# A change to a kernel

A Trainium2 kernel in raw Bass. Each change is traced through the code before it is run; then its result is given, and at the end why.

## The inputs

The reference program's inputs, by name, type and shape:

~~~text
L0_attn_x: float32 [4, 1024, 128]
L0_attn_W_in: float32 [128, 512]
L0_attn_conv_w: float32 [256, 4]
L0_attn_conv_b: float32 [256]
L0_attn_W_xproj: float32 [256, 40]
L0_attn_W_dt: float32 [8, 256]
L0_attn_b_dt: float32 [256]
L0_attn_A_log: float32 [256, 16]
L0_attn_D: float32 [256]
L0_attn_W_out: float32 [256, 128]
L0_ffn_wg: float32 [128, 8]
L0_ffn_w1: float32 [8, 128, 512]
L0_ffn_b1: float32 [8, 512]
L0_ffn_w2: float32 [8, 512, 128]
L0_ffn_b2: float32 [8, 128]
L1_attn_Wq: float32 [128, 128]
L1_attn_Wk: float32 [128, 128]
L1_attn_Wv: float32 [128, 128]
L1_attn_Wo: float32 [128, 128]
L1_attn_Wf1: float32 [128, 8]
L1_attn_Wf2: float32 [8, 128]
L1_attn_Wg1: float32 [128, 8]
L1_attn_Wg2: float32 [8, 128]
L1_attn_norm_weight: float32 [128]
L1_ffn_phi_w: float32 [2048, 128]
L1_ffn_phi_b: float32 [2048]
L1_ffn_expert_w: float32 [64, 128, 128]
L1_ffn_expert_b: float32 [64, 128]
~~~

## The kernel

This version passes the check below. Parts that the changes do not touch are left out, as marked.

~~~python
from contextlib import ExitStack
import numpy as np
import concourse.bass as bass
from concourse import mybir
F32 = mybir.dt.float32
BF16 = mybir.dt.bfloat16
U32 = mybir.dt.uint32
ALU = mybir.AluOpType
ACT = mybir.ActivationFunctionType
AX = mybir.AxisListType.X
P = 128
CHUNK = 512
EPS = 1e-5
LOWEST = -3.0e38
BATCH, TIME, D = 4, 1024, 128
TOKENS = BATCH * TIME
TILES = TOKENS // P
PER_BATCH = TIME // P
HALVES = TIME // CHUNK
CHUNKS = TOKENS // CHUNK
PER_CHUNK = CHUNK // P
E, K, H = 8, 2, 512
HB = H // P
CAP = K * (TOKENS // E)
SLOTS = E * CAP
ROW = D + 1
EC = CAP // CHUNK
FAR = float(1 << 20)
DI, DS, DCONV, RANK = 256, 16, 4, 8
DT = DI // P
CONV_PAD = DCONV - 1
# ... lines 32 to 39 left out
HW = SOFT // 2
GROUP = 4
PUT = 8
ENGINES = 5
KEPT = (0, 2, 3, 5)
GROUPS = BATCH * DT
SCANS = GROUPS * DS
# ... lines 47 to 52 stand in the diff
            return ctx.enter_context(nc.sbuf_tensor(name, shape, dt))
        sems = {}
        def sem(name):
            if name not in sems:
                sems[name] = ctx.enter_context(nc.semaphore(name))
            return sems[name]
        def ds(start, size):
            return bass.ds(start, size)
# ... lines 61 to 64 left out
        X = sb("X", [P, TILES, D])
        XN = sb("XN", [P, TILES, ROW])
        XT = sb("XT", [P, BATCH, CONV_PAD + TIME])
        ps = ctx.enter_context(nc.psum_tensor("ps", [P, 8, CHUNK], F32))
        loads = [[], []]
        def resident(name, shape, src, dt=F32):
# ... lines 71 to 75 left out
        rev = resident("rev", [P, E], a["k_rev"])
        row_id = resident("row_id", [P, TILES], a["k_row_id"])
        wg = resident("wg", [P, E], a["L0_ffn_wg"])
# ... lines 79 to 98 left out
        Wf2 = resident("Wf2", [HD, D], a["L1_attn_Wf2"])
        Wg2 = resident("Wg2", [HD, D], a["L1_attn_Wg2"])
        norm_w = resident("norm_w", [P, 1], a["h_norm_w"])
        head_mean = resident("head_mean", [P, P], a["k_head_mean"])
        tri = sb("tri", [P, P], BF16)
        identb = sb("identb", [P, P], BF16)
# ... lines 105 to 111 stand in the diff
        W_bc3 = sb("W_bc3", [P, DT, 96 + RANK])
        A_neg = sb("A_neg", [P, DT, DS])
        phi_b3 = sb("phi_b3", [P, SOFT], BF16)
        row128 = sb("row128", [P, P], BF16)
        stats = sb("stats", [P, TILES, 6])
        ln_s = sb("ln_s", [P, 9, TILES])
        stage = sb("stage", [P, HALVES, CHUNK])
# ... lines 119 to 138 left out
        cut = Cut()
        cut.at = ARENA - 6 * P
# ... lines 141 to 143 left out
        tri_f = cut([P])
# ... lines 145 to 148 left out
        cut = Cut()
        w1s = cut([2, H])
        w2s = cut([2, HB, D])
        dtile = cut([EC, PER_CHUNK, ROW])
        dT = stage
        hT = cut([EC, HB, CHUNK])
        yo = cut([YR, PER_CHUNK, D])
        yg = cut([TILES, K, D])
        g8 = [cut([TILES, E]) for _ in range(3)]
        g1 = [cut([TILES]) for _ in range(10)]
        mask = cut([K, TILES * E], BF16)
        run = [cut([K * TILES * E]) for _ in range(3)]
        g64 = [cut([K * TILES]) for _ in range(8)]
# ... lines 162 to 168 stand in the diff
        cut = Cut()
        uc = cut([DT, BATCH, TIME])
        zs = cut([DT, BATCH, TIME])
        delta = XN[:, :, :].rearrange("p a b -> p (a b)")[:, 0:BATCH * TIME]
        delta2 = cut([BATCH * TIME])
        BCs = cut([TOKENS], BF16)
        pre = cut.at
# ... lines 176 to 178 left out
        cut.at = pre
# ... lines 180 to 183 left out
        cut.at = pre
# ... lines 185 to 191 left out
        cut = Cut()
# ... lines 193 to 205 left out
        cut = Cut()
# ... lines 207 to 218 left out
        cut.at = combine_at
        Ec_odd = cut([ST, CHUNK])
        Ec = [cut([ST, CHUNK]), Ec_odd]
        cut.at = NEXP * D
# ... lines 223 to 226 left out
        cut.at = slots_at
# ... lines 228 to 240 left out
        def pbank(i, n=1):
            return ps[:, i, :] if n == 1 else ps[:, i:i + n, :].rearrange("p a b -> p (a b)")
        def over(t, n):
            return t.unsqueeze(2).to_broadcast([t.shape[0], t.shape[1], n])
# ... lines 245 to 252 left out
        def stage_end(eng, k):
            eng.drain().then_inc(sem("stage"), 1)
            eng.wait_ge(sem("stage"), ENGINES * k)
        def hold(eng, s, value):
            eng.wait_ge(s, value)
            if not isinstance(value, int):
                eng.nop(nofuse=True)
        def tap(d, h, j):
            return u_pad[:, d, CHUNK * h + j:CHUNK * (h + 1) + j]
        class Chain:
            def __init__(self, eng, name):
                self.eng, self.sem, self.n = eng, sem(name), 0
            def __call__(self, ins):
                self.n += 1
# ... lines 267 to 272 stand in the diff
        @block.sync
        def _(sp_):
            for b in range(BATCH):
                sp_.dma_start(X[:, PER_BATCH * b:PER_BATCH * (b + 1), :],
                              a["L0_attn_x"][b].rearrange("(j p) d -> p j d", p=P)).then_inc(sem(f"row_in{b}"), 16)
            for dst, src in loads[0]:
                sp_.dma_start(dst, src).then_inc(sem("consts0"), 16)
            def clear(t, name):
# ... lines 281 to 288 stand in the diff
                dsp = disp[m].rearrange("(e c j p) d -> p (e c) j d", c=EC, j=PER_CHUNK, p=P)
                def weights(e, b):
                    sp_.dma_start(w1s[:, b, :], a["L0_ffn_w1"][ds(e, 1), :, :].rearrange("a d h -> (a d) h"))\
                        .then_inc(sem(f"w_in{b}"), 16)
                    sp_.dma_start(w2s[:, b, :, :], a["L0_ffn_w2"][ds(e, 1), :, :].rearrange("a (k p) d -> p (a k) d", p=P))\
                        .then_inc(sem(f"w_in{b}"), 16)
# ... lines 295 to 300 stand in the diff
                        sp_.dma_start(prows[j].rearrange("(t p) -> t p", p=P), phi_part[j]).then_inc(sem("phi_b3"), 16)
                    sp_.wait_ge(sem("phi_b3"), 16 * 3)
                    sp_.dma_start(phi_b3[0:3, :], prows).then_inc(sem("phi_b3"), 16)
                for g in range(TILES // PUT):
                    sp_.wait_ge(sem(f"put{g}"), 16 * K * PUT * (m + 1))
                def rows(chunk, c, turned):
                    if not below(turned, 1):
                        sp_.wait_ge(sem("d_T"), turned)
                        sp_.wait_ge(sem("y_at"), turned)
                    sp_.dma_start(dtile[:, c, :, :], dsp[:, ds(chunk, 1), :, :].rearrange("p a j d -> p (a j) d"))\
                        .then_inc(sem(f"d_in{c}"), 16)
                def pair(i, first, last=False):
                    for p in range(2):
                        if not (last and p == 1):
                            for c in range(EC):
                                rows(4 * i + 2 * p + 2 + c, c, 16 * m + 4 * i + 2 * p + c + 1)
                            if not (first and p == 0):
                                sp_.wait_ge(sem("l2"), 16 * m + 4 * i + 2 * p)
# ... lines 319 to 324 left out
                pair(E // 2 - 1, False, True)
                for r in range(YR):
                    sp_.wait_ge(sem(f"y_put{r}"), 16 * PER_CHUNK * E // 2 * (m + 1))
                yv = ytok[m].rearrange("(t p q) d -> p t q d", p=P, q=K)
                for g in range(TILES // GROUP):
                    sp_.dma_start(yg[:, GROUP * g:GROUP * (g + 1), :, :], yv[:, GROUP * g:GROUP * (g + 1), :, :])\
# ... lines 331 to 337 stand in the diff
                sp_.dma_start(bvals[:, CHUNK * v:CHUNK * (v + 1)], Bf[:, CHUNK * v:CHUNK * (v + 1)]).then_inc(sem("stored"), 16)
            sp_.wait_ge(sem("stored"), 16 * CHUNKS)
            sp_.wait_ge(sem("pre_all"), 1)
            for g in range(SCANS):
                b, d, n = unit(g)
                if g >= NB:
                    sp_.wait_ge(sem("dBu"), g + 1 - NB)
                sp_.dma_start(Bs[:, g % NB, :], bvals[n, TIME * b:TIME * (b + 1)].partition_broadcast(P)).then_inc(sem(f"row_in{g % NB}"), 16)
            sp_.wait_ge(sem("ysum"), SCANS)
            sp_.dma_start(phiT[:, :], a["h_phi_wT"]).then_inc(sem("consts1"), 16)
            stage_end(sp_, 2)
            experts(1, 2)
            def soft(k, last=False):
                sp_.dma_start(We, a["L1_ffn_expert_w"].rearrange("n d h -> d n h")).then_inc(sem("we"), 16)
# ... lines 352 to 358 left out
            sp_.dma_start(head_sum, a["k_head_sum"]).then_inc(sem("head_sum"), 16)
            stage_end(sp_, 5)
            soft(5, True)
            for c in range(CHUNKS):
                sp_.wait_ge(sem("s_add"), CHUNKS + c + 1)
                sp_.dma_start(out.rearrange("b (j p) d -> p (b j) d", p=P)[:, 4 * c:4 * (c + 1), :], X[:, 4 * c:4 * (c + 1), :])\
                    .then_inc(sem("stored"), 16)
            sp_.wait_ge(sem("stored"), 2 * 16 * CHUNKS)
        @block.gpsimd
# ... lines 368 to 381 stand in the diff
                            disp[m], bass.IndirectOffsetOnAxis(ap=put_at[:, q * TILES + t:q * TILES + t + 1], axis=0),
                            XN[:, t, :], None, bounds_check=SLOTS - 1, oob_is_err=False)\
                            .then_inc(sem(f"put{t // PUT}"), 16)
                pool.wait_ge(sem("ytok_zero"), 16 * (m + 1))
                def store(i, first):
                    for r in range(YR):
                        hold(pool, sem("y_out"), 16 * m + YR * i + r + 1)
# ... lines 389 to 396 left out
            def input_term(g):
# ... lines 398 to 402 left out
                pool.tensor_tensor(w[g % NW], dtu[:, g // DS % 2, :], Bs[:, g % NB, :], ALU.mult).then_inc(sem("dBu"), 1)
            def output_term(g):
                hold(pool, sem("scan"), g + 1)
                hold(pool, sem("Cs"), g // 2 + 1)
                pool.tensor_tensor(w[g % NW], w[g % NW], Cs[:, g // 2 % 2, :], ALU.mult).then_inc(sem("hC_odd"), 1)
            input_term(0)
            input_term(1)
            for g in range(0, SCANS, 2):
                if g:
                    output_term(g - 1)
                if g + 2 < SCANS:
# ... lines 414 to 420 stand in the diff
                def normalise(u, r):
                    hold(pool, sem("rD"), u + 1)
                    if not below(u, RING):
                        hold(pool, sem("slotX"), u + 1 - RING)
                    pool.tensor_tensor(Dd[:, r, :].rearrange("p (n q) -> p n q", q=PSLOT),
                                       Ed[:, r, :].rearrange("p (n q) -> p n q", q=PSLOT),
                                       over(rD[:, r, :], PSLOT), ALU.mult).then_inc(sem("Dd"), 1)
                def shift(u, r):
# ... lines 429 to 431 left out
                    pool.tensor_tensor(Ed[:, r, :].rearrange("p (n q) -> p n q", q=PSLOT),
                                       Lc[:, r, :].rearrange("p (n q) -> p n q", q=PSLOT),
                                       over(mD[:, r, :], PSLOT), ALU.subtract).then_inc(sem("Es"), 1)
# ... lines 435 to 446 left out
            def gla(b, first):
                for v in range(HD):
                    hold(pool, sem("kv_scan"), HD * b + v + 1)
                    pool.tensor_tensor(kv[:, v % NKV, :], q_s[:, ds(b, 1), :].rearrange("p a t -> p (a t)"), kv[:, v % NKV, :],
                                       ALU.mult).then_inc(sem("qS"), 1)
# ... lines 452 to 455 left out
        def _(act):
            chain = Chain(act, "act_chain")
            act.preload_act_table_set("natural_log_exp_and_others")
            def ln_scale(n, c):
                hold(act, sem("ln_var"), 8 * n + c + 1)
                act.activation(ln_s[:, 6, ds(4 * c, 4)], ln_s[:, 5, ds(4 * c, 4)], ACT.Ln).then_inc(sem("ln_ln"), 1)
# ... lines 462 to 464 left out
            def ln_copies(n, b, h, bank):
                c = 2 * b + h
                if n in KEPT:
                    hold(act, sem("ln_x"), 8 * n + c + 1)
                    act.activation(XN[:, ds(4 * c, 4), 0:D], stage[:, h, :].rearrange("p (j d) -> p j d", d=D),
                                   ACT.Copy).then_inc(sem("ln_keep"), 1)
                hold(act, sem("ln_T"), 8 * n + c + 1)
                act.activation(XT[:, ds(b, 1), CONV_PAD + CHUNK * h:CONV_PAD + CHUNK * (h + 1)].rearrange("p a t -> p (a t)"),
                               pbank(bank), ACT.Copy).then_inc(sem("ln_XT"), 1)
# ... lines 474 to 478 left out
            def experts(m, k):
                hold(act, sem("g_diff"), m + 1)
                act.activation(g1[5], g1[4], ACT.Exp).then_inc(sem("g_exp"), 1)
                if m == 0:
                    act.wait_ge(sem("consts1"), 16 * len(loads[1]))
                    chain(act.activation(A_neg[:, :, :], A_log[:, :, :], ACT.Exp))
                    chain(act.activation(A_neg[:, :, :], A_neg[:, :, :], ACT.Copy, scale=-1.0))
                hold(act, sem("gates"), m + 1)
# ... lines 487 to 543 left out
            def low_rank(v, b, h):
                hold(act, sem("bc_ps"), v + 1)
                act.activation(BCs[0:96, ds(b * TIME + CHUNK * h, CHUNK)], pbank(6 + h)[0:96, :], ACT.Copy).then_inc(sem("dts"), 1)
                act.activation(dts[0:RANK, ds(b, 1), CHUNK * h:CHUNK * (h + 1)].rearrange("p a t -> p (a t)"),
                               pbank(6 + h)[96:96 + RANK, :], ACT.Copy).then_inc(sem("dts"), 1)
                act.activation(Bf[:, ds(b * TIME + CHUNK * h, CHUNK)], pbank(6 + h)[0:DS, :], ACT.Copy).then_inc(sem("dts"), 1)
            act.wait_ge(sem("prepared"), U_PADDED)
# ... lines 551 to 733 left out
                    ln_scale(5, 2 * b + h)
                    ln_copies(5, b, h, 6)
            stage_end(act, 5)
            soft(1, 5)
        @block.vector
        def _(dve):
            chain = Chain(dve, "dve_chain")
            dve.memset(zero[:, :], 0.0).then_inc(sem("prepared"), 1)
            chain(dve.memset(XT[:, :, 0:CONV_PAD], 0.0))
            def ln_statistics(n, c):
                v = 8 * n + c
                for j in range(PER_CHUNK):
                    ins = dve.bn_stats(stats[:, ds(4 * c + j, 1), :].rearrange("p a b -> p (a b)"),
                                       X[:, ds(4 * c + j, 1), :].rearrange("p a b -> p (a b)"))
                ins.then_inc(sem("ln_step"), 1)
                dve.wait_ge(sem("ln_step"), 3 * v + 1)
                even, odd = (lambda j: stats[:, ds(4 * c, 4), j]), (lambda j: stats[:, ds(4 * c, 4), 3 + j])
                two_mean, gap, m2, gap2, var0, var, _, _, mean = (ln_s[:, j, ds(4 * c, 4)] for j in range(9))
                dve.tensor_tensor(two_mean, even(1), odd(1), ALU.add)
                dve.tensor_tensor(gap, even(1), odd(1), ALU.subtract)
                dve.tensor_tensor(m2, even(2), odd(2), ALU.add).then_inc(sem("ln_step"), 1)
# ... lines 755 to 757 left out
                dve.tensor_scalar(var0, m2, 1.0 / D, EPS, ALU.mult, ALU.add).then_inc(sem("ln_step"), 1)
                dve.wait_ge(sem("ln_step"), 3 * v + 3)
                dve.tensor_tensor(var, var0, gap2, ALU.add).then_inc(sem("ln_var"), 1)
            def ln_apply(n, c, h):
                v = 8 * n + c
                dve.wait_ge(sem("ln_rstd"), v + 1)
                if not (isinstance(v, int) and v < 2):
                    dve.wait_ge(sem("ln_T"), v - 1)
                    if n in KEPT and not (isinstance(c, int) and c < 2):
                        dve.wait_ge(sem("ln_keep"), 8 * KEPT.index(n) + c - 1)
                for j in range(PER_CHUNK):
                    t = 4 * c + j
# ... lines 770 to 784 stand in the diff
                    dve.tensor_scalar(diag_D[:, d, :], ident[:, :], D_skip[:, d:d + 1], None, ALU.mult)
                dve.tensor_copy(W_bc3[:, :, 96:96 + RANK], W_x[:, :, 0:RANK])
                for j in range(3):
                    dve.tensor_copy(W_bc3[:, :, 32 * j:32 * (j + 1)], W_x[:, :, RANK:RANK + 32])
                for dst, src in ((identb, ident[:, :]), (row32, row32_f)):
                    chain(dve.tensor_copy(dst[:, :], src))
                chain(dve.memset(phi_b3[:, :], 0.0))
                chain(dve.memset(row128[:, :], 0.0))
                for j in range(EPT):
                    chain(dve.tensor_copy(row128[0:64, 32 * j:32 * (j + 1)], row32[0:64, :]))
                for j in range(3):
                    src = phi_rest if j else phi_f
                    chain(dve.tensor_copy(phi_part[j], src))
                    if j < 2:
                        chain(dve.tensor_tensor(phi_rest, src, phi_part[j], ALU.subtract))
# ... lines 800 to 845 stand in the diff
                chain(dve.tensor_tensor(gt2, e2, gt1, ALU.mult))
                for q, g in enumerate((gt1, gt2)):
                    chain(dve.scalar_tensor_tensor(gate[:, q, :], g, 0.5, ok[:, q, :], ALU.mult, ALU.mult))
                dve.nop().then_inc(sem("gates"), 1)
                if m == 0:
                    derive()
                for g in range(TILES // PUT):
                    dve.wait_ge(sem(f"put{g}"), 16 * PUT * (K * m + 1))
# ... lines 854 to 867 stand in the diff
                    dve.tensor_tensor(yo[:, r, :, :], pbank(6 + r % 2).rearrange("p (j d) -> p j d", d=D),
                                      b2[:, ds(e, 1), :].to_broadcast([P, PER_CHUNK, D]), ALU.add).then_inc(sem("y_out"), 1)
                def chunks(i, first, last=False):
                    for r in range(YR):
                        p, c = r // 2, r % 2
                        v = sbase + 4 * i + r
                        for hb in (1, 3):
                            dve.wait_ge(sem("l1"), HB * v + hb + 1)
                            dve.tensor_scalar(hT[:, c, hb, :], pbank(2 + hb),
                                              b1[:, ds(2 * i + p, 1), hb:hb + 1].rearrange("p a b -> p (a b)"), 0.0,
                                              ALU.add, ALU.max).then_inc(sem("hT_dve"), 1)
# ... lines 879 to 886 stand in the diff
                chunks(E // 2 - 1, False, True)
                add_bias(sbase + 15, 3, E - 1)
                for grp in range(TILES // GROUP):
                    dve.wait_ge(sem("y_sum"), 8 * m + grp + 1)
                    xb = X[:, GROUP * grp:GROUP * (grp + 1), :]
                    dve.tensor_tensor(xb, xb, pbank(2 + grp % 2).rearrange("p (j d) -> p j d", d=D), ALU.add)\
# ... lines 893 to 901 left out
            dve.nop().then_inc(sem("prepared"), 1)
            def split_bc(v, b, h):
# ... lines 904 to 907 left out
                dve.tensor_tensor(bcf[0:96, :], pbank(6 + h)[0:96, :], S[0:96, :], ALU.subtract).then_inc(sem("bc_rest"), 1)
# ... lines 909 to 912 left out
                dve.tensor_tensor(S[64:96, :], bcf[64:96, :], bcm[64:96, :], ALU.subtract).then_inc(sem("BCs"), 1)
            def project(b, first):
                for h in range(HALVES):
                    v = 2 * b + h
                    for j in range(1, DCONV):
                        for d in range(DT):
                            dve.wait_ge(sem(f"tap{d}"), 3 * v + j)
                            dve.scalar_tensor_tensor(cacc[:, d, :], tap(d, h, j), conv_w[:, d, j:j + 1], cacc[:, d, :],
                                                     ALU.mult, ALU.add).then_inc(sem(f"conv{d}" if j == DCONV - 1 else f"tap{d}"), 1)
# ... lines 922 to 925 left out
            def deltas(b, first):
                for h in range(HALVES):
# ... lines 928 to 934 left out
                    for d in range(DT):
                        dve.tensor_tensor(dlt[d][:, ds(b * TIME + CHUNK * h, CHUNK)], sp_relu[:, h, d, :], sp_ln[:, h, d, :],
                                          ALU.add).then_inc(sem("delta"), 1)
# ... lines 938 to 943 left out
            dve.nop().then_inc(sem("pre_all"), 1)
# ... lines 945 to 948 left out
            def spread_steps_times_u(q):
# ... lines 950 to 952 left out
                dve.tensor_tensor(dtu[:, q % 2, :], pbank(0, 2), uc[:, d, b, :], ALU.mult).then_inc(sem("dtu"), 1)
# ... lines 954 to 958 left out
            def output_term(g):
                dve.wait_ge(sem("scan"), g + 1)
                dve.wait_ge(sem("bc"), g + 2)
                dve.tensor_tensor(w[g % NW], w[g % NW], pbank(0, 2), ALU.mult).then_inc(sem("hC_even"), 1)
            def gated(q):
                b, d = q // DT, q % DT
                dve.wait_ge(sem("ysum"), DS * (q + 1))
                dve.tensor_tensor(uc[:, d, b, :], pbank(6, 2), zs[:, d, b, :], ALU.mult).then_inc(sem("yz"), 1)
# ... lines 967 to 969 left out
            for g in range(0, SCANS, 2):
# ... lines 971 to 973 left out
                    spread_steps_times_u(q + 1)
                scan(g + 1)
                output_term(g)
# ... lines 977 to 991 stand in the diff
                base = UNITS * s
                def maxima(u, t, r):
                    dve.wait_ge(sem("Lc"), u + 1)
                    if not below(u, RING):
                        dve.wait_ge(sem("Es"), u + 1 - RING)
                    dve.tensor_reduce(mD[:, r, :], Lc[:, r, :].rearrange("p (n q) -> p n q", q=PSLOT), AX, ALU.max)\
# ... lines 998 to 1023 left out
                dve.scalar_tensor_tensor(mCs[:, :, PSLOT:2 * PSLOT], mxC[:, 0, :, :], -1.0, mCs[:, :, 0:PSLOT],
                                         ALU.mult, ALU.subtract).then_inc(sem("mCs"), 1)
                for h in range(2):
                    dve.wait_ge(sem("slot_m"), 2 * s + h + 1)
                    dve.tensor_tensor(slotA[:, 1024 * h:1024 * (h + 1)], slotX[:, 1024 * h:1024 * (h + 1)], pbank(2 * h, 2),
                                      ALU.subtract).then_inc(sem("slot_c"), 1)
                for h in range(2):
                    dve.wait_ge(sem("slot_r"), 2 * s + h + 1)
                    dve.tensor_tensor(slotA[:, 1024 * h:1024 * (h + 1)], slotA[:, 1024 * h:1024 * (h + 1)],
                                      slotB[:, 1024 * h:1024 * (h + 1)], ALU.mult).then_inc(sem("slot_n"), 1)
                for g in range(4):
# ... lines 1035 to 1037 left out
                    dve.tensor_tensor(Yt[:, 4 * g:4 * (g + 1), :], pbank(4 + g).rearrange("p (s h) -> p s h", h=D),
                                      eb[:, 4 * g:4 * (g + 1), :], ALU.add).then_inc(sem("Yt"), 1)
                base = CHUNKS * s
                def normalise(v, c):
                    ec = Ec[c]
                    for j, (dst, lo, hi) in enumerate(((t8[:, 0:4, :], ec[:, 0:4, :], ec[:, 4:8, :]),
# ... lines 1044 to 1050 left out
                        dve.tensor_tensor(dst, lo, hi, ALU.add).then_inc(sem("tree"), 1)
# ... lines 1052 to 1087 left out
            ins.then_inc(sem("prepared"), 1)
            def gla_in(b, first):
                for h in range(HALVES):
                    v = 2 * b + h
                    for j, (t, c) in enumerate(((q_s, float(HD) ** -0.5), (k_s, 1.0))):
                        dve.wait_ge(sem("qk_sig"), 2 * v + j + 1)
                        dve.scalar_tensor_tensor(t[:, ds(b, 1), CHUNK * h:CHUNK * (h + 1)].rearrange("p a t -> p (a t)"),
                                                 pbank(j), c, sg[:, j, :], ALU.mult, ALU.mult).then_inc(sem("qk"), 1)
# ... lines 1096 to 1099 left out
            def gated(b):
                dve.wait_ge(sem("osum"), HD * (b + 1))
                dve.tensor_tensor(og[:, ds(b, 1), :].rearrange("p a t -> p (a t)"), g_s[:, ds(b, 1), :].rearrange("p a t -> p (a t)"),
                                  pbank(4, 2), ALU.mult).then_inc(sem("og"), 1)
            def heads(v):
# ... lines 1105 to 1107 left out
                dve.scalar_tensor_tensor(nrm[:, v % 2, :], og[:, v // 2, CHUNK * (v % 2):CHUNK * (v % 2 + 1)],
                                         norm_w[:, 0:1], rms[:, 1, :], ALU.mult, ALU.mult).then_inc(sem("nrm"), 1)
            def attended(v):
                dve.wait_ge(sem("a_out"), v + 1)
                xb = X[:, 4 * v:4 * (v + 1), :]
                dve.tensor_tensor(xb, xb, pbank(7).rearrange("p (j d) -> p j d", d=D), ALU.add).then_inc(sem("a_add"), 1)
# ... lines 1114 to 1130 left out
            for b in range(BATCH):
                kb, fb = k_s[:, b, :], f_s[:, b, :]
                for v in range(HD):
# ... lines 1134 to 1137 left out
                    dve.tensor_tensor(kv[:, v % NKV, :], kb, pbank(2 * (v % 2), 2), ALU.mult).then_inc(sem("kv"), 1)
                    dve.wait_ge(sem("kv"), n + 1)
                    dve.tensor_tensor_scan(kv[:, v % NKV, :], fb, kv[:, v % NKV, :], 0.0, ALU.mult, ALU.add)\
                        .then_inc(sem("kv_scan"), 1)
                    if b:
                        beside(b - 1, v)
            for step in range(HD):
                beside(BATCH - 1, step)
            stage_end(dve, 5)
# ... lines 1147 to 1153 stand in the diff
                pe.wait_ge(sem("ln_x"), v + 1)
                if not (isinstance(v, int) and v == 0):
                    pe.wait_ge(sem("ln_XT"), v)
# ... lines 1157 to 1183 stand in the diff
                    if not (isinstance(v, int) and v < 2):
                        pe.wait_ge(sem("dT"), v - 1)
                    for j in range(PER_CHUNK):
                        ins = pe.transpose(pbank(c)[:, P * j:P * (j + 1)], dtile[:, c, j, 0:D], ident[:, :])
                    ins.then_inc(sem("d_T"), 1)
# ... lines 1189 to 1195 left out
                def layer2(v, c, p):
                    pe.wait_ge(sem("hT_act"), 2 * (v + 1))
                    pe.wait_ge(sem("hT_dve"), 2 * (v + 1))
                    if not (isinstance(v, int) and v < 2):
                        pe.wait_ge(sem("y_out"), v - 1)
                    for j in range(PER_CHUNK):
                        for hb in range(HB):
# ... lines 1203 to 1209 stand in the diff
                        for c in range(EC):
                            v = base + 4 * i + 2 * p + c
                            if c == 0:
                                pe.wait_ge(sem(f"w_in{p}"), 32 * (4 * m + i + 1))
                            layer1(v, c, p)
                            if not (last and p == 1 and c == 1):
                                turn(v + 1, 1 - c, 8 * m + 2 * i + p + 1 + c)
# ... lines 1217 to 1298 left out
            def add(g):
# ... lines 1300 to 1312 left out
            for g in range(0, SCANS, 2):
# ... lines 1314 to 1316 left out
                if g:
                    if g % DS == 2:
                        skip(g // DS)
                    add(g - 2)
                spread(g)
                if g:
                    add(g - 1)
# ... lines 1324 to 1330 stand in the diff
                    t = PER_CHUNK * c + j
                    at = P * (t % PER_BATCH)
                    for d in range(DT):
# ... lines 1334 to 1347 stand in the diff
                base = UNITS * s
                pe.wait_ge(sem("consts1"), 16 * (len(loads[1]) + 1))
                pe.wait_ge(sem("phi_b3"), 16 * 4)
                def logits(u, t, r):
                    h = r % 2
                    if h == 0:
                        pe.wait_ge(sem("xts"), TILES * s + t + 1)
# ... lines 1355 to 1357 left out
                    for c in range(2):
                        at = HW * h + CHUNK * c
# ... lines 1360 to 1362 left out
                def gather(u, t, r, start, stop):
                    h = r % 2
                    pe.wait_ge(sem("Dd"), u + 1)
                    if h == 0:
                        pe.wait_ge(sem("xns"), TILES * s + t + 1)
# ... lines 1368 to 1381 left out
                for h in range(2):
                    pe.wait_ge(sem("clipped"), 2 * s + h + 1)
                    for c in range(2):
                        at = 1024 * h + CHUNK * c
# ... lines 1386 to 1392 left out
                for h in range(2):
                    pe.wait_ge(sem("mCT"), 4 * s + 2 * (h + 1))
                    pe.wait_ge(sem("slot_sq"), 2 * s + h + 1)
                    for c in range(2):
                        at = 1024 * h + CHUNK * c
# ... lines 1398 to 1400 left out
                def logits_T(v, b, c, early, beside=None):
                    for t in range(ST):
# ... lines 1403 to 1407 left out
                        pe.matmul(pbank(t % 4), row128[:, :],
                                  mCT[:, ds(b * TIME + CHUNK * c, CHUNK)], start=False, stop=True).then_inc(sem("LT"), 1)
# ... lines 1410 to 1489 left out
            def mean_square(v):
# ... lines 1491 to 1493 left out
                if v > 1 and v % 2 == 0:
                    pe.wait_ge(sem("ln_XT"), 8 * 5 + v)
# ... lines 1496 to 1517 left out
            pe.wait_ge(sem("prepared"), V_SPREAD)
# ... lines 1519 to 1555 left out
def kernel(**inputs):
# ... lines 1557 to 1578 left out
    disp = [nc.dram_tensor(f"slot_inputs{m}", (SLOTS, ROW), F32, kind="Internal").ap() for m in range(2)]
    ytok = [nc.dram_tensor(f"token_outputs{m}", (K * TOKENS, D), F32, kind="Internal").ap() for m in range(2)]
# ... lines 1581 to 1585 left out
~~~

## The check

Each version is built for the chip and then run in the instruction-level simulator with its race detector on. The run must end, and the outputs must be finite and agree with the reference within bounds. A version can fail by a data race, a semaphore race, a deadlock, NaN or inf, wrong values, a read of memory that it has not written, or a refusal by the build. The simulator fills memory that was never written with NaN and refuses most reads of bytes that still belong to an earlier tile. The race detector takes semaphore waits and drains, with what follows from them, as order. Queue order serves between TensorE's matmuls and transposes, except in the row-tile case below; on another engine it does not order a compute instruction's write after an earlier compute instruction's read, whatever the distance. It also counts as data races, when nothing orders them, two engines on one PSUM bank and 32-partition quadrant, reads included; two matmuls from different row tiles of one tiling mode into one bank and quadrant; and two Pool instructions in which different Q7 cores both read or both write the same 16 partitions, the cores being counted from each operand's start partition. A wait on an engine's compute instruction covers its earlier compute instructions. Most reads of SBUF or PSUM bytes last written under another tensor's name are refused, padding included.

## Change 1, to the kernel above

~~~diff
--- before.py
+++ after.py
@@ -47,6 +47,9 @@
 NW = 6
 YR = 4
 NB = 4
+ROUTES = ((0, 1), (1, 3), (3, 5), (5, 7), (7, 8))
+R = len(ROUTES) + 1
+CHOOSE, LOCATE = {2: 0, 4: 1, 6: 2}, {3: 0, 5: 1, 7: 2}
 def build(nc, a, out, disp, ytok, bvals, prows):
     with ExitStack() as ctx:
         def sb(name, shape, dt=F32):
@@ -105,7 +108,7 @@
         row32 = sb("row32", [96, 32], BF16)
         onesb = sb("onesb", [P, P], BF16)
         mean_w = sb("mean_w", [P, P])
-        ones64 = sb("ones64", [P, K * TILES])
+        segs = sb("segs", [P, 44 * E])
         eps = sb("eps", [P, 1])
         zero = sb("zero", [P, ROW])
         diag_D = sb("diag_D", [P, DT, P])
@@ -162,7 +165,10 @@
         gate = cut([K, TILES])
         rank = cut([K, TILES])
         put_at = cut([K * TILES], U32)
-        empty = cut([YR, PER_CHUNK])
+        empty = cut([YR, PER_CHUNK], U32)
+        row_at = cut([YR, PER_CHUNK], U32)
+        carry = cut([E])
+        twice = cut([E])
         y_at = cut([YR * PER_CHUNK], U32)
         diag_g = cut([K * TILES, P])
         assert cut.at <= setup_at, (cut.at, setup_at)
@@ -267,6 +273,9 @@
                 ins.then_inc(self.sem, 1)
                 self.eng.wait_ge(self.sem, self.n)
         ZEROED, BIAS_SPLIT, U_PADDED, V_SPREAD = 1, 2, 3, 4
+        def segments(n):
+            at = {4: 0, 8: 4 * E, TILES: 12 * E}[n]
+            return segs[:, at:at + n * E]
         def unit(g):
             return g // (DT * DS), g // DS % DT, g % DS
         block = ctx.enter_context(nc.Block())
@@ -281,8 +290,6 @@
                 width = t.shape[1]
                 sp_.dma_start(t.rearrange("(p a) d -> p a d", p=P),
                               zero[:, 0:width].unsqueeze(1).to_broadcast([P, SLOTS // P, width])).then_inc(sem(name), 16)
-            sp_.wait_ge(sem("prepared"), ZEROED)
-            clear(disp[0], "disp_zero")
             for dst, src in loads[1]:
                 sp_.dma_start(dst, src).then_inc(sem("consts1"), 16)
             def experts(m, k):
@@ -295,6 +302,7 @@
                 weights(0, 0)
                 weights(1, 1)
                 if m == 0:
+                    sp_.wait_ge(sem("prepared"), ZEROED)
                     clear(ytok[0], "ytok_zero")
                     sp_.wait_ge(sem("prepared"), BIAS_SPLIT)
                     for j in range(3):
@@ -331,7 +339,6 @@
                         .then_inc(sem(f"got{g}"), 16)
                 stage_end(sp_, k + 1)
             experts(0, 0)
-            clear(disp[1], "disp_zero")
             clear(ytok[1], "ytok_zero")
             for v in range(CHUNKS):
                 sp_.wait_ge(sem("dts"), 3 * (v + 1))
@@ -368,14 +375,16 @@
         def _(pool):
             pool.memset(onesb[:, :], 1.0).then_inc(sem("ones"), 1)
             pool.memset(mean_w[:, :], 1.0 / P).then_inc(sem("ones"), 1)
-            pool.memset(ones64[:, :], 1.0).then_inc(sem("ones"), 1)
+            pool.memset(segs[:, :], 1.0).then_inc(sem("ones"), 1)
+            pool.wait_ge(sem("ones"), 3)
+            for n in (PER_CHUNK, 2 * PER_CHUNK, TILES):
+                pool.memset(segments(n).rearrange("p (e t) -> p e t", t=n)[:, :, 0:1], 0.0).then_inc(sem("ones"), 1)
             pool.memset(eps[:, :], EPS).then_inc(sem("ones"), 1)
             def experts(m, k):
-                pool.wait_ge(sem("disp_zero"), 16 * (m + 1))
-                pool.wait_ge(sem("ln_keep"), CHUNKS * (m + 1))
-                for q in range(K):
-                    hold(pool, sem("slots"), K * m + q + 1)
-                    for t in range(TILES):
+                for q, r, c0, c1 in [(0, r, *ROUTES[r]) for r in range(R - 1)] + [(1, R - 1, 0, CHUNKS)]:
+                    hold(pool, sem("slots"), R * m + r + 1)
+                    hold(pool, sem("ln_keep"), CHUNKS * m + c1)
+                    for t in range(PER_CHUNK * c0, PER_CHUNK * c1):
                         if q and t % PUT == 0:
                             hold(pool, sem("second"), TILES // PUT * m + t // PUT + 1)
                         pool.indirect_dma_start(
@@ -414,7 +423,7 @@
                     input_term(g + 2)
                     input_term(g + 3)
             output_term(SCANS - 1)
-            stage_end(pool, 2)
+            pool.drain().then_inc(sem("stage"), 1)
             experts(1, 2)
             def soft(s, k):
                 base = UNITS * s
@@ -770,15 +779,76 @@
                     ins = dve.tensor_scalar(stage[:, h, D * j:D * (j + 1)], X[:, ds(t, 1), :].rearrange("p a d -> p (a d)"),
                                             ln_s[:, 8, ds(t, 1)], ln_s[:, 7, ds(t, 1)], ALU.subtract, ALU.mult)
                 ins.then_inc(sem("ln_x"), 1)
+            incl, loc, _ = run
+            place, base, slot, far = (g64[j].rearrange("p (a b) -> p a b", b=TILES) for j in (0, 3, 4, 5))
+            def bank_of(r, q):
+                return pbank((7, 4)[r % 2])[:, 0:TILES * E].rearrange("p (t e) -> p t e", e=E) if q == 0 else g8[2]
+            def choose(m, r, q=0):
+                c0, c1 = ROUTES[r] if q == 0 else (0, CHUNKS)
+                ts = slice(PER_CHUNK * c0, PER_CHUNK * c1)
+                n = PER_CHUNK * (c1 - c0)
+                if q == 0:
+                    dve.wait_ge(sem("logits"), (R - 1) * m + r + 1)
+                src = bank_of(r, q)[:, ts, :]
+                revb = rev[:, :].unsqueeze(1).to_broadcast([P, n, E])
+                mq = mask[:, q, :].rearrange("p (t e) -> p t e", e=E)[:, ts, :]
+                chain(dve.tensor_reduce(g1[q][:, ts], src, AX, ALU.max))
+                chain(dve.tensor_tensor(g8[0][:, ts, :], src, over(g1[q][:, ts], E), ALU.is_equal))
+                chain(dve.tensor_tensor(g8[1][:, ts, :], g8[0][:, ts, :], revb, ALU.mult))
+                chain(dve.tensor_reduce(rank[:, q, ts], g8[1][:, ts, :], AX, ALU.max))
+                dve.tensor_tensor(mq, g8[1][:, ts, :], over(rank[:, q, ts], E), ALU.is_equal).then_inc(sem("masks"), 1)
+                dve.wait_ge(sem("masks"), R * m + r + 1)
+                if q == 0:
+                    chain(dve.scalar_tensor_tensor(g8[2][:, ts, :], mq, LOWEST, src, ALU.mult, ALU.add))
+            def locate(m, r, q=0):
+                c0, c1 = ROUTES[r] if q == 0 else (0, CHUNKS)
+                ts = slice(PER_CHUNK * c0, PER_CHUNK * c1)
+                n = PER_CHUNK * (c1 - c0)
+                mq = mask[:, q, :].rearrange("p (t e) -> p t e", e=E)[:, ts, :]
+                dve.wait_ge(sem("counts"), R * m + r + 1)
+                by_e = incl[:, 0:n * E].rearrange("p (e t) -> p e t", t=n)
+                here = loc[:, 0:n * E].rearrange("p (t e) -> p t e", e=E)
+                chain(dve.tensor_tensor_scan(incl[:, 0:n * E], segments(n), pbank(5)[:, TILES * E:TILES * E + n * E], 0.0,
+                                             ALU.mult, ALU.add))
+                chain(dve.tensor_tensor(here, incl[:, 0:n * E].rearrange("p (e t) -> p t e", t=n),
+                                        pbank(5)[:, 0:n * E].rearrange("p (t e) -> p t e", e=E), ALU.add))
+                if r:
+                    chain(dve.tensor_tensor(here, here, carry.unsqueeze(1).to_broadcast([P, n, E]), ALU.add))
+                    chain(dve.tensor_tensor(carry, carry, by_e[:, :, n - 1], ALU.add))
+                else:
+                    chain(dve.tensor_copy(carry, by_e[:, :, n - 1]))
+                chain(dve.tensor_tensor(here, here, mq, ALU.mult))
+                dve.tensor_scalar(base[:, q, ts], rank[:, q, ts], -float(CAP), float(SLOTS - 1), ALU.mult, ALU.add)
+                chain(dve.tensor_reduce(place[:, q, ts], here, AX, ALU.add))
+                dve.tensor_scalar(far[:, q, ts], place[:, q, ts], CAP + 0.5, FAR, ALU.is_gt, ALU.mult)
+                chain(dve.tensor_tensor(slot[:, q, ts], place[:, q, ts], base[:, q, ts], ALU.add))
+                dve.tensor_tensor(put_at[:, TILES * q + PER_CHUNK * c0:TILES * q + PER_CHUNK * c1], slot[:, q, ts], far[:, q, ts],
+                                  ALU.add).then_inc(sem("slots"), 1)
+            def number_rows():
+                chain(dve.tensor_copy(XN[:, :, D], row_id[:, :]))
+            def route_rest(m):
+                for r in (3, 4):
+                    choose(m, r)
+                    locate(m, r)
+                choose(m, R - 1, 1)
+                locate(m, R - 1, 1)
             for c in range(CHUNKS):
                 if c % 2 == 0:
                     dve.wait_ge(sem(f"row_in{c // 2}"), 16)
                 ln_statistics(0, c)
+                if c == 1:
+                    dve.wait_ge(sem("consts0"), 16 * len(loads[0]))
+                    chain(dve.tensor_scalar(tri[:, :], tri_f, -1.0, None, ALU.add))
+                    number_rows()
+                    dve.wait_ge(sem("ones"), 6)
+                if c in LOCATE:
+                    locate(0, LOCATE[c])
                 if c:
                     ln_apply(0, c - 1, (c - 1) % 2)
+                if c in CHOOSE:
+                    choose(0, CHOOSE[c])
             ln_apply(0, CHUNKS - 1, 1)
-            dve.wait_ge(sem("consts0"), 16 * len(loads[0]))
-            chain(dve.tensor_copy(tri[:, :], tri_f))
+            route_rest(0)
             def derive():
                 dve.wait_ge(sem("consts1"), 16 * len(loads[1]))
                 for d in range(DT):
@@ -800,46 +870,11 @@
                 dve.nop().then_inc(sem("prepared"), 1)
             dve.wait_ge(sem("ones"), 4)
             def experts(m, k):
-                dve.wait_ge(sem("logits"), m + 1)
-                lg = pbank(7)[:, 0:TILES * E].rearrange("p (t e) -> p t e", e=E)
-                revb = rev[:, :].unsqueeze(1).to_broadcast([P, TILES, E])
-                m1, m2, d21, e2, den, gt1, gt2 = g1[0], g1[1], g1[4], g1[5], g1[6], g1[7], g1[8]
-                incl, loc, tmp = run
-                place, ok, lc, base, slot, far = (g.rearrange("p (a b) -> p a b", b=TILES) for g in g64[0:6])
-                wide = TILES * E
-                chain(dve.tensor_copy(XN[:, :, D], row_id[:, :]))
-                for q, top in enumerate((m1, m2)):
-                    src = lg if q == 0 else g8[2]
-                    mq = mask[:, q, :].rearrange("p (t e) -> p t e", e=E)
-                    chain(dve.tensor_reduce(top, src, AX, ALU.max))
-                    chain(dve.tensor_tensor(g8[0], src, over(top, E), ALU.is_equal))
-                    chain(dve.tensor_tensor(g8[1], g8[0], revb, ALU.mult))
-                    chain(dve.tensor_reduce(rank[:, q, :], g8[1], AX, ALU.max))
-                    chain(dve.tensor_tensor(mq, g8[1], over(rank[:, q, :], E), ALU.is_equal))
-                    dve.nop().then_inc(sem("masks"), 1)
-                    if q == 0:
-                        chain(dve.scalar_tensor_tensor(g8[2], mq, LOWEST, lg, ALU.mult, ALU.add))
-                    else:
-                        dve.tensor_tensor(d21, m2, m1, ALU.subtract).then_inc(sem("g_diff"), 1)
-                    dve.wait_ge(sem("counts"), 2 * m + q + 1)
-                    at = slice(wide * q, wide * (q + 1))
-                    before = TILES * (q + 1)
-                    tv = pbank(6)[:, 0:wide * (q + 1)].rearrange("p (t e) -> p t e", e=E)
-                    iv = incl[:, 0:wide * (q + 1)].rearrange("p (t e) -> p t e", e=E)
-                    for e in range(E):
-                        ins = dve.tensor_tensor_scan(iv[:, :, e], ones64[:, 0:before], tv[:, :, e], 0.0, ALU.mult, ALU.add)
-                    chain(ins)
-                    chain(dve.tensor_tensor(tmp[:, at], incl[:, at], pbank(6)[:, at], ALU.subtract))
-                    chain(dve.tensor_tensor(loc[:, at], tmp[:, at], pbank(5)[:, at], ALU.add))
-                    chain(dve.tensor_tensor(tmp[:, at], loc[:, at], mask[:, q, :], ALU.mult))
-                    chain(dve.tensor_reduce(place[:, q, :], tmp[:, at].rearrange("p (t e) -> p t e", e=E), AX, ALU.add))
-                    dve.tensor_scalar(ok[:, q, :], place[:, q, :], CAP + 0.5, None, ALU.is_lt)
-                    dve.tensor_scalar(lc[:, q, :], place[:, q, :], float(CAP), -1.0, ALU.min, ALU.add)
-                    chain(dve.tensor_scalar(base[:, q, :], rank[:, q, :], -float(CAP), float(SLOTS), ALU.mult, ALU.add))
-                    dve.tensor_tensor(slot[:, q, :], base[:, q, :], lc[:, q, :], ALU.add)
-                    chain(dve.tensor_scalar(far[:, q, :], ok[:, q, :], -FAR, FAR, ALU.mult, ALU.add))
-                    dve.tensor_tensor(put_at[:, TILES * q:TILES * (q + 1)], far[:, q, :], slot[:, q, :], ALU.add)\
-                        .then_inc(sem("slots"), 1)
+                d21, e2, den, gt1, gt2 = g1[4], g1[5], g1[6], g1[7], g1[8]
+                ok = g64[1].rearrange("p (a b) -> p a b", b=TILES)
+                dve.tensor_tensor(d21, g1[1], g1[0], ALU.subtract).then_inc(sem("g_diff"), 1)
+                chain(dve.tensor_scalar(twice, carry, 2.0, None, ALU.mult))
+                chain(dve.tensor_scalar(ok, place, CAP + 0.5, None, ALU.is_lt))
                 dve.wait_ge(sem("g_exp"), m + 1)
                 chain(dve.tensor_scalar(den, e2, 1.0, None, ALU.add))
                 chain(dve.reciprocal(gt1, den))
@@ -854,14 +889,16 @@
                     ids = XN[:, PUT * g:PUT * (g + 1), D]
                     dve.tensor_scalar(ids, ids, 1.0, None, ALU.add).then_inc(sem("second"), 1)
                 sbase = 16 * m
-                def places(v, r, loaded, used):
-                    rows = dtile[:, r % 2, :, D]
-                    dve.wait_ge(sem(f"d_in{r % 2}"), 16 * loaded)
+                def places(v, r, loaded, used, e):
+                    c = r % 2
                     if not below(used, 1):
                         dve.wait_ge(sem(f"y_put{r}"), 16 * PER_CHUNK * used)
-                    dve.tensor_scalar(empty[:, r, :], rows, 0.5, FAR, ALU.is_lt, ALU.mult).then_inc(sem("empty"), 1)
+                    dve.tensor_scalar(empty[:, r, :], row_id[:, PER_CHUNK * c:PER_CHUNK * (c + 1)],
+                                      twice[:, ds(e, 1)], FAR, ALU.is_gt, ALU.mult)
+                    dve.wait_ge(sem(f"d_in{c}"), 16 * loaded)
+                    dve.tensor_scalar(row_at[:, r, :], dtile[:, c, :, D], -1.0, None, ALU.add).then_inc(sem("empty"), 1)
                     dve.wait_ge(sem("empty"), v + 1)
-                    dve.scalar_tensor_tensor(y_at[:, PER_CHUNK * r:PER_CHUNK * (r + 1)], rows, -1.0, empty[:, r, :], ALU.add, ALU.add)\
+                    dve.tensor_tensor(y_at[:, PER_CHUNK * r:PER_CHUNK * (r + 1)], row_at[:, r, :], empty[:, r, :], ALU.max)\
                         .then_inc(sem("y_at"), 1)
                 def add_bias(v, r, e):
                     dve.wait_ge(sem("l2"), v + 1)
@@ -879,8 +916,8 @@
                         if not (first and r == 0):
                             add_bias(v - 1, (r - 1) % YR, 2 * i + p if c == 1 else 2 * i + p - 1)
                         if not (last and r == YR - 1):
-                            places(v + 1, (r + 1) % YR, 8 * m + 2 * i + (r + 1) // 2 + 1, 4 * m + i + (r + 1) // YR)
-                places(sbase, 0, 8 * m + 1, 4 * m)
+                            places(v + 1, (r + 1) % YR, 8 * m + 2 * i + (r + 1) // 2 + 1, 4 * m + i + (r + 1) // YR, 2 * i + (r + 1) // 2)
+                places(sbase, 0, 8 * m + 1, 4 * m, 0)
                 chunks(0, True)
                 with dve.Fori(1, E // 2 - 1) as i:
                     chunks(i, False)
@@ -977,15 +1014,21 @@
                 if q and g % DS == 0:
                     gated(q - 1)
             gated(GROUPS - 1)
+            number_rows()
             for c in range(CHUNKS):
                 dve.wait_ge(sem("m_out"), c + 1)
                 xb = X[:, 4 * c:4 * (c + 1), :]
                 chain(dve.tensor_tensor(xb, xb, pbank(c % 4).rearrange("p (j d) -> p j d", d=D), ALU.add))
                 dve.nop().then_inc(sem("m_add"), 1)
                 ln_statistics(2, c)
+                if c in LOCATE:
+                    locate(1, LOCATE[c])
                 if c:
                     ln_apply(2, c - 1, (c - 1) % 2)
+                if c in CHOOSE:
+                    choose(1, CHOOSE[c])
             ln_apply(2, CHUNKS - 1, 1)
+            route_rest(1)
             stage_end(dve, 2)
             experts(1, 2)
             def soft(s, k):
@@ -1147,7 +1190,7 @@
             soft(1, 5)
         @block.tensor
         def _(pe):
-            pe.wait_ge(sem("ones"), 4)
+            pe.wait_ge(sem("ones"), 7)
             pe.wait_ge(sem("consts0"), 16 * len(loads[0]))
             def ln_turn(n, c, h, bank):
                 v = 8 * n + c
@@ -1157,27 +1200,43 @@
                 for j in range(PER_CHUNK):
                     ins = pe.transpose(pbank(bank)[:, P * j:P * (j + 1)], stage[:, h, P * j:P * (j + 1)], ident[:, :])
                 ins.then_inc(sem("ln_T"), 1)
-            def gates(n, c):
-                pe.wait_ge(sem("ln_XT"), 8 * n + c + 1)
+            def gates(m, c):
+                r = [c < c1 for c0, c1 in ROUTES].index(True)
+                pe.wait_ge(sem("ln_XT"), 16 * m + c + 1)
+                if r >= 2:
+                    pe.wait_ge(sem("slots"), R * m + r - 1)
                 for t in range(PER_CHUNK * c, PER_CHUNK * (c + 1)):
                     b, j = t // PER_BATCH, t % PER_BATCH
-                    ins = pe.matmul(pbank(7)[:, E * t:E * (t + 1)], XT[:, b, CONV_PAD + P * j:CONV_PAD + P * (j + 1)], wg[:, :],
-                                    start=True, stop=True)
-                if c == CHUNKS - 1:
+                    ins = pe.matmul(pbank((7, 4)[r % 2])[:, E * t:E * (t + 1)], XT[:, b, CONV_PAD + P * j:CONV_PAD + P * (j + 1)],
+                                    wg[:, :], start=True, stop=True)
+                if c + 1 == ROUTES[r][1]:
                     ins.then_inc(sem("logits"), 1)
-            for c in range(CHUNKS):
-                ln_turn(0, c, c % 2, 0)
-                if c:
-                    gates(0, c - 1)
-            gates(0, CHUNKS - 1)
+            def count(m, r, q=0):
+                c0, c1 = ROUTES[r] if q == 0 else (0, CHUNKS)
+                at = slice(PER_CHUNK * c0 * E, PER_CHUNK * c1 * E)
+                n = PER_CHUNK * (c1 - c0) * E
+                pe.wait_ge(sem("masks"), R * m + r + 1)
+                if r:
+                    pe.wait_ge(sem("slots"), R * m + r)
+                pe.matmul(pbank(5)[:, 0:n], tri[:, :], mask[:, q, at], start=True, stop=True)
+                pe.matmul(pbank(5)[:, TILES * E:TILES * E + n], onesb[:, :], mask[:, q, at].rearrange("p (t e) -> p e t", e=E),
+                          start=True, stop=True).then_inc(sem("counts"), 1)
+            def stream(m, turn, ahead=None):
+                for c in range(CHUNKS):
+                    if ahead:
+                        ahead(c)
+                    turn(c)
+                    if c + 1 in CHOOSE:
+                        count(m, CHOOSE[c + 1])
+                    if c == CHUNKS - 1:
+                        count(m, 3)
+                    gates(m, c)
+                count(m, 4)
+                count(m, R - 1, 1)
+            stream(0, lambda c: ln_turn(0, c, c % 2, 0))
             def xt(b, h, shift=0):
                 return XT[:, ds(b, 1), CONV_PAD + CHUNK * h - shift:CONV_PAD + CHUNK * (h + 1) - shift].rearrange("p a t -> p (a t)")
             def experts(m, k):
-                for q in range(K):
-                    at = slice(TILES * E * q, TILES * E * (q + 1))
-                    pe.wait_ge(sem("masks"), K * m + q + 1)
-                    pe.matmul(pbank(5)[:, at], tri[:, :], mask[:, q, :], start=True, stop=True)
-                    pe.matmul(pbank(6)[:, at], onesb[:, :], mask[:, q, :], start=True, stop=True).then_inc(sem("counts"), 1)
                 base = 16 * m
                 def turn(v, c, loaded):
                     pe.wait_ge(sem(f"d_in{c}"), 16 * loaded)
@@ -1203,7 +1262,7 @@
                             ins = pe.matmul(pbank(6 + c)[:, P * j:P * (j + 1)], hT[:, c, hb, P * j:P * (j + 1)], w2s[:, p, hb, :],
                                             start=(hb == 0), stop=(hb == HB - 1))
                     ins.then_inc(sem("l2"), 1)
-                pe.wait_ge(sem("slots"), K * (m + 1))
+                pe.wait_ge(sem("slots"), R * (m + 1))
                 turn(base, 0, 8 * m + 1)
                 def chunks(i, first, last=False):
                     for p in range(2):
@@ -1324,7 +1383,7 @@
             add(SCANS - 2)
             add(SCANS - 1)
             pe.wait_ge(sem("yz"), GROUPS)
-            for c in range(CHUNKS):
+            def project_out(c):
                 if c >= 4:
                     pe.wait_ge(sem("m_add"), c - 3)
                 for j in range(PER_CHUNK):
@@ -1334,14 +1393,9 @@
                         ins = pe.matmul(pbank(c % 4)[:, P * j:P * (j + 1)], uc[:, d, t // PER_BATCH, at:at + P], W_out[:, d, :],
                                         start=(d == 0), stop=(d == DT - 1))
                 ins.then_inc(sem("m_out"), 1)
-                if c > 1:
-                    ln_turn(2, c - 2, c % 2, 6)
-                if c > 2:
-                    gates(2, c - 3)
-            for c in range(CHUNKS - 3, CHUNKS):
-                if c > CHUNKS - 3:
-                    ln_turn(2, c, c % 2, 6)
-                gates(2, c)
+            for c in range(3):
+                project_out(c)
+            stream(1, lambda c: ln_turn(2, c, c % 2, 6), lambda c: project_out(c + 3) if c + 3 < CHUNKS else None)
             stage_end(pe, 2)
             experts(1, 2)
             def soft(s, k):
~~~

### Trace

1. The hunks in order.
- Constants: ROUTES, R=6, CHOOSE, LOCATE.
- `ones64` gives way to `segs`, 44*E columns.
- The arena gains `row_at`, `carry` and `twice`, and `empty` becomes U32.
- `segments(n)` is added.
- Sync: both `clear(disp[m], "disp_zero")` calls go, and the ZEROED wait moves in front of the `ytok` clear.
- Pool: segs memsets are added (`ones` now ends at 7), the `disp_zero` wait goes, puts are issued by route, and stage 2 becomes a drain and increment without a wait.
- Vector: `choose`, `locate`, `number_rows` and `route_rest` touch banks 7, 4 and 5 and `masks`, `counts`, `slots`. `experts` shrinks and `places` is rewritten. Stage 2 calls the same helpers.
- Tensor: `gates`, `count`, `stream` and `project_out`; `slots` is awaited at R*(m+1).

2. Segments. The sizes 4, 8 and 32 tiles start at 0, 4E and 12E and end at 44E, which is the allocation. Pool waits for `ones` 3 before it zeroes each segment's first column. Counting 3+3+1 gives 7, which PE awaits. Vector awaits 6, which covers the three zeroing memsets. The scan multiplies by 0 at each expert's first tile, so it restarts per expert.

3. Does the numbering keep its value? `tri` becomes tri_f-1, so bank 5 holds tri@mask minus the tile total. Adding the inclusive scan gives the one-based place within the route, and `carry` adds earlier routes. The base is now SLOTS-1 where it was SLOTS, while `lc` had subtracted 1. Both give slot = base + place - 1. For q=1, r=5, `carry` holds all first choices, as the old scan over 2*TILES did. The arithmetic agrees.

4. Hand run for m=0. PE c=0 runs turn 0 and gates 0, giving `logits` 1. Vector c=2 applies chunk 1 and then `choose(0,0)` awaits `logits` 1. PE c=1 runs turn 1, then count 0 on `masks` 1. Vector c=3 locates route 0 on `counts` 1, giving `slots` 1. PE c=3 runs count 1 (`masks` 2 from Vector c=4, `slots` 1) and gates 3 (`slots` 1). PE c=5 needs `masks` 3 and `slots` 2, and Vector has located route 1 at c=5 and chosen route 2 at c=6. PE c=7 needs `masks` 4, which rests on `logits` 4 from gates 6. Then gates 7 waits for `slots` 3. After that, count 4 needs `masks` 5 and `slots` 4, and count 5 needs 6 and 5. No cycle appears in the printed lines. ACT's loop order is left out, but every copy needed lies at or below the chunk Vector has already given statistics for.

5. m=1. `logits` starts from 5, `masks`, `counts` and `slots` from 6. PE issues projections 0 to 2, then projection 3 at c=0, and projection 4 at c=1 on `m_add` 1. The last, 7, at c=4 awaits `m_add` 4, which Vector gives at its c=3. Vector at c=6 needs projection 6, issued at PE c=3 before that turn. This closes too.

6. Banks. Routes 0, 2 and 4 use bank 7; routes 1 and 3 use bank 4. Gates of route r>=2 await the slots of route r-2, after its choose has read the bank. Within a layer, each `count` after the first rewrites bank 5 only after `pe.wait_ge(sem("slots"), R * m + r)`. Its two matmuls each complete in one instruction and end at column 512 at most, so one clearing the other's bits does no harm, by the Trainium skill's PSUM page. In stage 2, bank 7's earlier reader is covered by `yz`. Projection uses 0 to 3 and turns use 6.

7. Does stage 2 routing write live arena bytes? `uc` and `zs` take words 0 to 16384. Expert buffers before `g8` are 1024+1024+1032+4096+2048+8192=17416 words. The routing tiles therefore lie above `zs`, on `delta2` and `BCs`. Those fed scans that `ysum` and `gated(GROUPS - 1)` have already collected. `number_rows` on XN, where `delta` lived, follows the same gate.

8. Vector hazards. `incl`, `loc` and `carry` are chained between uses; `base` and `far` precede a chained instruction on the same engine whose wait covers them. `empty[r]` and `row_at[r]` are rewritten only after `y_put{r}`, which follows the scatter that uses `y_at`. Each `tensor_tensor` takes at most one PSUM input. The first rewrite in m=1 lies behind a stage end.

9. Pool. Puts of a route await `slots` and `ln_keep` up to c1. Second choices await `second`, so `put{g}` reaches 16*8 only with the first choices. Pool's stage increment without a wait cannot be mistaken for stage 3's, because its next one follows experts 1, whose `y_out` needs the others past stage 2.

10. `places`. With `row_id` = 2*token+1 as the old `ytok` indexing implies, row_id > 2*count marks slot position >= count. The expert argument 2i+(r+1)//2 is 2i+1 at r=1 and 2i+2 at r=3, as needed. `twice` is written by a chained instruction before it is read.

11. What does a load find in a slot nobody put? CAP is 2*4096/8=1024 and SLOTS is 8192, exactly the number of token choices. Unless every expert draws exactly 1024, some slots stay empty. `disp` is an Internal DRAM tensor and its only remaining writer is the indirect put, its clear having been removed. `dsp[:, ds(chunk, 1), :, :]` nevertheless loads every row of all 16 chunks. For empty rows these loads therefore read the simulator's NaN fill.

12. Is that NaN contained? For the index, `row_at` casts NaN-1 to U32 and `ALU.max` with FAR keeps the address out of bounds if the cast gives any integer. That half looks intended. The features are not masked: `pe.transpose(..., dtile[:, c, j, 0:D], ident)` takes all 128 rows. By the TensorE page of the Trainium skill this is in.T @ identity. If it is evaluated as products, NaN*0 poisons the valid tokens of a partly filled group. If it only moves data, the NaN stays in empty columns, through both layers and `add_bias`, and its store is dropped. The Trainium skill does not say what a transpose does with NaN. Either way NaN passes through PE, ACT and Vector, and a read of unwritten DRAM takes place.

13. Remaining: the counts matmul has an [E, T] moving view against a flat output; element counts match and no printed rule refuses it. Whether `ones` is awaited at 4 by ACT for `eps` is left out.

14. Weighing. The schedule, the banks and the numbering hold. The one fault that every schedule meets is the removed clear: expert chunks load never-written rows, and the NaN reaches real computation on the way even if the index guard holds. The forecast is NaN on the way or in an output. The doubt is that the rewritten `places` shows garbage rows were expected, and a data-moving transpose would confine them.

Verdict before the run: it produces NaN or inf (chance of passing: 42 in 100).

### Result

The version produced NaN or inf.

~~~text
NonfiniteError: slot_inputs0 has 1161 nan elements, 1.7578125%
~~~

## Trying a fix

Step 11 found it. The 1161 NaN elements of `slot_inputs0` are 9 unput rows of `ROW` = 129; at 1.7578125% the operand holds 66048, one 512-row chunk. Rows need writing before puts, so both clears and Pool's wait return. Clamping `row_at` keeps a zero row's -1 from U32.

~~~diff
--- before.py
+++ after.py
@@ -291,4 +291,6 @@
                 sp_.dma_start(t.rearrange("(p a) d -> p a d", p=P),
                               zero[:, 0:width].unsqueeze(1).to_broadcast([P, SLOTS // P, width])).then_inc(sem(name), 16)
+            sp_.wait_ge(sem("prepared"), ZEROED)
+            clear(disp[0], "disp_zero")
             for dst, src in loads[1]:
                 sp_.dma_start(dst, src).then_inc(sem("consts1"), 16)
@@ -340,4 +342,5 @@
                 stage_end(sp_, k + 1)
             experts(0, 0)
+            clear(disp[1], "disp_zero")
             clear(ytok[1], "ytok_zero")
             for v in range(CHUNKS):
@@ -382,4 +385,5 @@
             pool.memset(eps[:, :], EPS).then_inc(sem("ones"), 1)
             def experts(m, k):
+                pool.wait_ge(sem("disp_zero"), 16 * (m + 1))
                 for q, r, c0, c1 in [(0, r, *ROUTES[r]) for r in range(R - 1)] + [(1, R - 1, 0, CHUNKS)]:
                     hold(pool, sem("slots"), R * m + r + 1)
@@ -897,5 +901,5 @@
                                       twice[:, ds(e, 1)], FAR, ALU.is_gt, ALU.mult)
                     dve.wait_ge(sem(f"d_in{c}"), 16 * loaded)
-                    dve.tensor_scalar(row_at[:, r, :], dtile[:, c, :, D], -1.0, None, ALU.add).then_inc(sem("empty"), 1)
+                    dve.tensor_scalar(row_at[:, r, :], dtile[:, c, :, D], -1.0, 0.0, ALU.add, ALU.max).then_inc(sem("empty"), 1)
                     dve.wait_ge(sem("empty"), v + 1)
                     dve.tensor_tensor(y_at[:, PER_CHUNK * r:PER_CHUNK * (r + 1)], row_at[:, r, :], empty[:, r, :], ALU.max)\
~~~

Every slot row is zeroed before Pool's first put of its layer, so the chunk loads read written memory, and an empty row's index becomes the larger of 0 and `FAR`, out of bounds. The waits add no cycle: the clear needs only the first Vector memset, and `disp[1]` is cleared after `experts(0, 0)`. What remains is a second fault hidden behind the NaN, in left-out ACT waits or the early routing of the second layer; that is the main doubt. Chance of passing: 77 in 100.

The patched version passed the check.

The pass confirms that zeroing both `disp` tensors before their puts removes the NaN; the patched version was not run on a chip. The patch cures the fault. It gives up the change's removal of the two clears, so puts again wait for `disp_zero`; routing by route stays. No run tested the clamp in `row_at` alone. Restoring the zero-id test in `places`, which adds `FAR`, is another way to guard the index.

## Why change 1 failed

The rule that decides the case is the check's: memory that was never written holds NaN, and a version can fail by reading it. `CAP` is 1024 and `SLOTS` is 8192, equal to the K*TOKENS choices, so any uneven draw leaves slots that no put writes. Before the change, the clear of each `disp` tensor and Pool's wait on `disp_zero` protected these loads.

Harm on a chip is unclear. The failing `places` sends empty rows out of bounds by `ALU.max` with `FAR`, provided that casting the stale id to U32 is harmless. Whether stale features stay in their own columns through `pe.transpose` was not run.

The trace in hindsight. The verdict before the run was right, and step 11 decided it. The message confirms that empty slots exist.

The result settles step 14's doubt for the simulator: the NaN was reported under `slot_inputs0` itself, so the guard in `places` could not help. The message names the source of the chunk loads, not an output, so it does not bear out the words of steps 12 and 14 that NaN goes on into PE, ACT and Vector. It leaves open step 12's two questions, the NaN-to-U32 cast and the transpose of NaN, which the patched version no longer meets.

Step 4 rested on ACT's left-out loop order, step 10 on the inferred contents of `row_id`, and step 13 left ACT's wait on `ones` open. The patched version keeps the lines that these steps concern and passed the check.

To carry over. When a change removes the zeroing of a buffer filled by a data-dependent scatter, compare the rows the scatter must write with the rows later loads read. A guard on the resulting indices does not initialise the rows that are loaded.
